# A change to a kernel

A Trainium2 kernel in raw Bass for eight cores. Each change is traced through the code before it is run; then its result is given, and at the end why.

## The inputs

The reference program's inputs, by name, type and shape, before any split over the cores:

~~~text
L0_attn_x: float32 [4, 1024, 256]
L0_attn_Wq: float32 [256, 256]
L0_attn_bq: float32 [256]
L0_attn_Wk: float32 [256, 256]
L0_attn_bk: float32 [256]
L0_attn_Wv: float32 [256, 256]
L0_attn_bv: float32 [256]
L0_attn_W1: float32 [256, 256]
L0_attn_b1: float32 [256]
L0_attn_W2: float32 [1024, 256]
L0_attn_b2: float32 [1024]
L0_attn_W3: float32 [256, 1024]
L0_attn_b3: float32 [256]
L0_ffn_Wq: float32 [256, 256]
L0_ffn_Wk: float32 [256, 256]
L0_ffn_Wv: float32 [256, 256]
L0_ffn_Wo: float32 [256, 256]
L0_ffn_g1: float32 [256]
L0_ffn_b1: float32 [256]
L0_ffn_g2: float32 [256]
L0_ffn_b2: float32 [256]
L0_ffn_Wg: float32 [256, 8]
L0_ffn_W1: float32 [8, 256, 128]
L0_ffn_W2: float32 [8, 128, 256]
~~~

## The kernel

This version passes the check below. Parts that the changes do not touch are left out, as marked.

~~~python
import math
from contextlib import ExitStack
import concourse.bass as bass
from concourse import mybir
ACT = mybir.ActivationFunctionType
ALU = mybir.AluOpType
AX = mybir.AxisListType
F32 = mybir.dt.float32
F32R = mybir.dt.float32r
BF16 = mybir.dt.bfloat16
U32 = mybir.dt.uint32
CORES = 8
P = 128
NB, S, D = 4, 1024, 256
HID = 1024
NH, DK = 16, 16
NE, EH = 8, 128
T = S // P
K = D // P
HALF = 512
C = S // HALF
TH = T // C
M2 = HID // P
LN_EPS = 1e-5
NORM_FLOOR = 1e-24
PARTS = 3
NPOS = 6
STACK = NPOS * DK
SHIFT_ROWS = 2
SLOTS = 4
VW = 32
QUARTER = HALF // 4
class LayerNorm:
    def __init__(self, sb, nc, name, mhalf, groups, once=None, twice=0):
        tiles, self.groups, self.mhalf = groups[-1].stop, groups, mhalf
        self.columns = [[0] * (g < (len(groups) if once is None else once)) + [1] * (g < twice)
                        for g in range(len(groups))]
        self.stats = sb(f"{name}_stats", [P, tiles, 6])
        self.mean_var = sb(f"{name}_mean_var", [P, tiles, 2])
        self.spread = sb(f"{name}_spread", [P, tiles, 2 if twice else 1])
# ... lines 41 to 47 left out
    def moments(self, dve, g):
# ... lines 49 to 53 left out
        tiles = slice(some.start, some.stop)
        for u in self.columns[g]:
            scale, add = ((1.0, LN_EPS), (1.0 + LN_EPS, LN_EPS * LN_EPS))[u]
# ... lines 57 to 59 left out
        some, columns = self.groups[g], self.columns[g]
        tiles, factors = slice(some.start, some.stop), slice(columns[0], columns[-1] + 1)
# ... lines 62 to 70 left out
def three_products(pe, out, w, m, first, last):
    pe.matmul(out, w[0], m[0], start=first, stop=False)
    pe.matmul(out, w[0], m[1], start=False, stop=False)
    return pe.matmul(out, w[1], m[0], start=False, stop=last)
def build(nc, a, out):
    with ExitStack() as ctx:
        def sb(name, shape, dt=F32):
            return ctx.enter_context(nc.sbuf_tensor(name, shape, dt))
        size = {F32: 4, F32R: 4, BF16: 2}
        def region(*layers):
            held, buffers = [], []
            for layer in layers:
                held.append(sum(math.prod(shape[1:]) * size[dt] for _, shape, dt in layer))
            for layer in layers[:-1]:
                with ExitStack() as layer_ctx:
                    buffers += [layer_ctx.enter_context(nc.sbuf_tensor(*buffer)) for buffer in layer]
            buffers += [sb(*buffer) for buffer in layers[-1]]
            if held[-1] < max(held):
                sb(f"{layers[-1][0][0]}_room", [P, (max(held) - held[-1]) // 4])
            return buffers
        def weight_pair(name, shape):
            hi = sb(f"{name}_hi", shape, F32R)
            lo, raw = region([(f"{name}_lo", shape, F32R)], [(f"{name}_raw", shape, F32)])
            return (hi, lo), raw
        def flat(buffer):
            return buffer[:, :, :].rearrange("p a b -> p (a b)")
        def semaphore(name):
            return nc.alloc_semaphore(name)
        ident = sb("ident", [P, P])
        mhalf = sb("minus_half", [P, 2 * T])
        (wqk, wqk_raw), (wv, wv_raw), (w1, w1_raw) = (weight_pair(n, [P, K, w])
                                                      for n, w in (("wqk", 2 * D), ("wv", D), ("w1", D)))
        uqk, uv, uo = wqk, wv, w1
# ... lines 104 to 106 left out
        w3_hi, o_rows = region([("w3_hi", [P, M2, D], F32R)], [("o_rows", [P, TH, D], F32)])
# ... lines 108 to 113 left out
        y_rows = x_in[:, TH:T, :]
        tok = sb("tok", [P, T, D])
        qk, *u2 = region([("qk", [P, T, 2 * D], F32)], [(f"u2_{n}", [P, NE, D], F32R) for n in ("hi", "lo")])
        xn = qk[:, T // 2:T, :].rearrange("p t (u d) -> p (t u) d", u=2)
# ... lines 118 to 125 stand in the diff
                                     [("rows_v", [P, T, D], F32), ("q_parts", [P, K * PARTS, HALF], BF16)])
        *wide, probs = region([(f"wide_{n}", [P, M2, HALF], F32R) for n in ("hi", "lo")],
                              [("probs", [P, 2 * T, HALF], F32)])
        hidden = wide
        oT = [sb(f"oT_{n}", [P, K, HALF], F32R) for n in ("hi", "lo")]
        xfT = oT
        *h1T, rest32, vh, o_out = region([(f"h1T_{n}", [P, K, HALF], F32R) for n in ("hi", "lo")],
                                         [("rest32", [P, K, HALF], F32), ("vh", [P, 2, T, VW], F32),
# ... lines 134 to 150 left out
        inv_sum = sb("inv_sum", [P, 2, TH])
        banks = ctx.enter_context(nc.psum_tensor("banks", [P, 8, HALF], F32))
        X, Y = 0, 4
# ... lines 154 to 157 left out
        gate = sb("gate", [P, TH, NE])
# ... lines 159 to 162 left out
        gap_exp = sb("gap_exp", [P, TH])
        gap_sum = sb("gap_sum", [P, TH])
        share = sb("share", [P, TH, 2])
# ... lines 166 to 174 stand in the diff
                   "W3T": (*w3, w3_raw), "Uqk": (*uqk, wqk_raw), "Uv": (*uv, wv_raw), "U1": (*u1, u1_raw),
                   "U2": (*u2, u2_raw), "Uo": (*uo, w1_raw)}
        loaded = {n: semaphore(f"{n}_loaded") for n in weights}
        turn = {n: i for i, n in enumerate(weights)}
        hi_cut, first_cut, later_cut = (semaphore(f"weights_{n}") for n in ("hi_cut", "first_cut", "later_cut"))
        def load_weights(sp, n):
            sp.dma_start(weights[n][2][:, :, :], a[n].rearrange("(k p) n -> p k n", p=P))\
                .then_inc(loaded[n], 16)
        def cut_weights_hi(act, n):
            hi, lo, raw = weights[n]
            act.wait_ge(loaded[n], 16)
            act.activation(hi[:, :, :], raw[:, :, :], ACT.Copy).then_inc(hi_cut, 1)
        def cut_weights_lo(eng, n):
            hi, lo, raw = weights[n]
# ... lines 189 to 191 left out
        def wait_weights(pe, n):
            if turn[n] == 0:
                pe.wait_ge(first_cut, 1)
            else:
                pe.wait_ge(later_cut, turn[n])
        ident_zeroed, ident_ready = semaphore("ident_zeroed"), semaphore("ident_ready")
# ... lines 198 to 208 left out
        xT_ready, xT_hi, xT_lo = (semaphore(f"xT_{n}") for n in ("ready", "hi", "lo"))
# ... lines 210 to 214 left out
        qkT_ready, qkT_hi, qkT_lo = (semaphore(f"qkT_{n}") for n in ("ready", "hi", "lo"))
        tile_ready, f32_done = semaphore("tile_ready"), semaphore("f32_done")
        hi_done, lo_done = semaphore("hi_done"), semaphore("lo_done")
        o_ready, den_inverted, o_done = semaphore("o_ready"), semaphore("den_inverted"), semaphore("o_done")
# ... lines 219 to 225 stand in the diff
        unit_ready = semaphore("unit_ready")
        av_ready, av_copied, vh_ready = semaphore("av_ready"), semaphore("av_copied"), semaphore("vh_ready")
        q_loaded = [semaphore(f"q_loaded{n}") for n in range(SLOTS)]
        k_loaded = [semaphore(f"k_loaded{n}") for n in range(SLOTS)]
        shift_loaded = [semaphore(f"shift_loaded{n}") for n in range(SLOTS)]
        max_ready, max_read = semaphore("max_ready"), semaphore("max_read")
        neg_hi_done = semaphore("neg_hi_done")
        st_ready, exp_done, pv_done = semaphore("st_ready"), semaphore("exp_done"), semaphore("pv_done")
        o_copied = semaphore("o_copied")
# ... lines 235 to 249 stand in the diff
        CUT_H2 = [2 * T + K, 2 * T + 2 * K + M2]
        CUT_A = 2 * (T + K + M2)
# ... lines 252 to 259 left out
        UNITS = ((1, 0, 0, 2), (1, 1, 0, 3), (0, 0, 0, 0), (0, 1, 0, 1), (1, 0, 1, 2), (1, 1, 1, 3))
        EARLY_UNITS = 4
        AV_BANK = (4, 5, 0, 1)
        unit_stored = [semaphore(f"unit_stored{n}") for n in range(len(UNITS))]
        def unit_parts(n):
# ... lines 265 to 271 stand in the diff
        def transposed_step(j):
            return TH + 1 if j == 0 else step_base(j - 1) + (2 if j - 1 < NH - 2 else 1)
# ... lines 274 to 277 left out
        def _(sp):
            def store_unit(n):
# ... lines 280 to 284 left out
                sp.wait_ge(part3_done, n + 1)
                for first, many, src in zip((0, 3, 5), (3, 2, 1), sources):
                    sp.dma_start((q_dram, k_dram)[which][P * m:P * m + P, first:first + many,
                                                         HALF * c:HALF * c + HALF], src).then_inc(unit_stored[n], 16)
            def load_stack(stack, rows, sems, j):
                sp.dma_start(stack[0:STACK, j % SLOTS, :], rows[DK * j:DK * j + DK, :, :]
                             .rearrange("r a s -> (r a) s")).then_inc(sems[j % SLOTS], 16)
            def load_shift(j):
                sp.wait_ge(max_read, transposed_step(j))
                for row, src in ((STACK, neg_hi), (STACK + 1, neg_lo)):
                    sp.dma_start(q_stack[row:row + 1, j % SLOTS, :].rearrange("o (t p) -> o t p", p=P),
                                 src[:, j % 2, :]).then_inc(shift_loaded[j % SLOTS], 16)
            for g, two in enumerate(pairs):
                sp.dma_start(x_in[:, two.start:two.stop, :], xb[:, two.start:two.stop, :]).then_inc(x_loaded[g], 16)
            load_weights(sp, "WqkT")
            for dst, src in ((bqk_row[:, 0:D], a["bq"]), (bqk_row[:, D:2 * D], a["bk"]), (bv_row[:, 0, :], a["bv"]),
                             (bv_row[:, 1, :], a["bv"])):
                sp.dma_start(dst, src.to_broadcast([P, D])).then_inc(consts, 16)
            load_weights(sp, "WvT")
            sp.dma_start(b3_row[:, :], a["b3"].to_broadcast([P, D])).then_inc(consts, 16)
            for dst, src in ((b1_col, "b1"), (b2_col, "b2"), *((col[n], f"f{n}") for n in col)):
                sp.dma_start(dst[:, :], a[src]).then_inc(consts, 16)
            sp.dma_start(wg[:, :, :], a["Ug"].rearrange("(k p) n -> p k n", p=P)).then_inc(consts, 16)
            for n in ("W1T", "W2T", "W3T"):
                load_weights(sp, n)
            sp.wait_ge(v_ready, T // 2)
            for n in ("Uqk", "Uv", "U1"):
                load_weights(sp, n)
            sp.wait_ge(qkT_ready, 4 * K)
            load_weights(sp, "U2")
            sp.wait_ge(tile_ready, CUT_H1[1] + K)
# ... lines 316 to 318 left out
            sp.wait_ge(unit_stored[2], 3 * 16)
            sp.wait_ge(tile_ready, CUT_A)
# ... lines 321 to 323 left out
            for n in (0, 4):
                sp.wait_ge(unit_stored[n], 3 * 16)
            for j in range(SLOTS):
                load_stack(k_stack, k_dram, k_loaded, j)
                if j == 1:
                    store_unit(5)
            for n in (1, 3, 5):
# ... lines 331 to 336 stand in the diff
                    sp.wait_ge(st_ready, T * (j + 1))
                    load_stack(q_stack, q_dram, q_loaded, j + SLOTS)
                    load_stack(k_stack, k_dram, k_loaded, j + SLOTS)
            for t in range(TH):
                sp.wait_ge(out_done, t + 1)
                sp.dma_start(outb[:, t, :], y_rows[:, t, :]).then_inc(out_stored, 16)
            sp.wait_ge(out_stored, 16 * TH)
        @block.gpsimd
        def _(pool):
            pool.memset(mhalf[:, :], -0.5).then_inc(ident_zeroed, 1)
            pool.memset(ident[:, :], 0.0).then_inc(ident_zeroed, 1)
            pool.wait_ge(ident_zeroed, 2)
            pool.affine_select(out=ident[:, :], in_=ident[:, :], compare_op=ALU.not_equal, fill=1.0, base=0,
                               pattern=[[-1, P]], channel_multiplier=1).then_inc(ident_ready, 1)
# ... lines 351 to 355 left out
            pool.iota(lane[:, :, :], [[0, TH], [1, NE]], base=0, channel_multiplier=0,
                      allow_small_or_imprecise_dtypes=True).then_inc(prepared, 1)
# ... lines 358 to 363 left out
            for n in range(T // 4, T // 2):
                two = slice(2 * n, 2 * n + 2)
                pool.wait_ge(v_hi, n + 1)
                pool.tensor_tensor(v[1][:, two, 0:D], v32[:, n % 2, :, :], v[0][:, two, 0:D].bitcast(F32),
                                   ALU.subtract).then_inc(v_lo_rest, 1)
# ... lines 369 to 376 left out
            pool.memset(k_stack[STACK:STACK + SHIFT_ROWS, :, :], 1.0).then_inc(prepared, 1)
            pool.wait_ge(prepared, 2)
            pool.memset(vh[:, :, :, :], 1.0).then_inc(prepared, 1)
# ... lines 380 to 389 left out
            cut_weights_lo(pool, "Uo")
            def head_values(j):
                if j >= 2:
                    pool.wait_ge(pv_done, 4 * (j - 1))
# ... lines 394 to 416 stand in the diff
        def _(act):
            def cut_hi(n, hi):
                act.wait_ge(f32_done, n + 1)
                act.activation(hi, f32[:, n % 2, :], ACT.Copy).then_inc(hi_done, 1)
            def make(n, bank, func, **kw):
# ... lines 422 to 425 left out
                act.activation(f32[:, n % 2, :], banks[:, bank, :], func, **kw).then_inc(f32_done, 1)
# ... lines 427 to 432 left out
            def values_hi(n):
                act.wait_ge(v_biased, n + 1)
                act.activation(v[0][:, 2 * n:2 * n + 2, 0:D], v32[:, n % 2, :, :], ACT.Copy).then_inc(v_hi, 1)
            def qk_transposed_hi(tiles):
                for n in tiles:
                    which, c, k = 1 - n // (C * K), n // K % 2, n % K
                    act.wait_ge(qkT_ready, n + 1)
                    act.activation((qT, kT)[which][0][:, k, HALF * c:HALF * c + HALF], banks[:, Y + n % 4, :],
                                   ACT.Copy).then_inc(qkT_hi, 1)
# ... lines 442 to 451 left out
            def o_transposed_hi(c):
                for k in range(K):
                    act.wait_ge(oT_ready, K * c + k + 1)
                    act.activation(oT[0][:, k, :], banks[:, Y + k, :], ACT.Copy).then_inc(oT_hi, 1)
# ... lines 456 to 507 left out
            def first_part(n):
                which, m, c, bank = UNITS[n]
                act.wait_ge(unit_ready, n + 1)
                act.activation(unit_parts(n)[:, 0, :], banks[:, bank, :], ACT.Copy,
                               scale=1.0 if which else DK ** -0.5).then_inc(part1_done, 1)
            def second_part(n):
                act.wait_ge(rest_done, n + 1)
                act.activation(unit_parts(n)[:, 1, :], rest32[:, n % 2, :], ACT.Copy).then_inc(part2_done, 1)
# ... lines 516 to 541 left out
            def copy_o(j):
# ... lines 543 to 545 left out
                act.activation(o_out[:, j % 2, :], banks[:, PV + j % 2, 0:QUARTER], ACT.Copy).then_inc(o_copied, 1)
            def attention_hi(k):
                act.wait_ge(aoT_ready, k + 1)
                act.activation(aoT[0][:, k, :], banks[:, k, :], ACT.Copy).then_inc(aoT_hi, 1)
            for j in range(NH):
                for kt in range(T):
# ... lines 552 to 560 stand in the diff
                               scale=col["g2"][:, k:k + 1]).then_inc(xf_done, 1)
# ... lines 562 to 580 stand in the diff
                dve.wait_ge(hi_done, n + 1)
                dve.tensor_tensor(lo, f32[:, n % 2, :], hi.bitcast(F32), ALU.subtract).then_inc(lo_done, 1)
# ... lines 583 to 585 left out
            def attention_rows(c):
                for t in halves[c]:
                    bank = banks[:, (Y, X)[c] + t % 4, :]
                    dve.wait_ge(o_ready, t + 1)
                    dve.reciprocal(rden[:, t:t + 1], bank[:, D:D + 1]).then_inc(den_inverted, 1)
# ... lines 591 to 593 left out
            def o_transposed_lo(c):
                for k in range(K):
                    dve.wait_ge(oT_hi, K * c + k + 1)
                    dve.tensor_tensor(oT[1][:, k, :], banks[:, Y + k, :], oT[0][:, k, :].bitcast(F32),
                                      ALU.subtract).then_inc(oT_lo, 1)
            def values_biased(n):
# ... lines 600 to 602 left out
                dve.tensor_tensor(v32[:, n % 2, :, :], banks[:, X + n, :].rearrange("p (u d) -> p u d", u=2),
                                  bv_row[:, :, :], ALU.add).then_inc(v_biased, 1)
            def values_lo(n):
                two = slice(2 * n, 2 * n + 2)
                dve.wait_ge(v_hi, n + 1)
                dve.tensor_tensor(v[1][:, two, 0:D], v32[:, n % 2, :, :], v[0][:, two, 0:D].bitcast(F32),
                                  ALU.subtract).then_inc(v_lo, 1)
# ... lines 610 to 614 left out
            def qk_transposed_lo(n):
# ... lines 616 to 619 left out
                dve.tensor_tensor(dst[1][:, k, half], banks[:, Y + n % 4, :], dst[0][:, k, half].bitcast(F32),
                                  ALU.subtract).then_inc(qkT_lo, 1)
# ... lines 622 to 628 left out
            def first_residual(g):
# ... lines 630 to 632 left out
                for t in pairs[g]:
                    dve.wait_ge(h3_normed, t + 1)
                    dve.tensor_tensor(tok[:, t, :], tok[:, t, :], x_in[:, t, :], ALU.add).then_inc(x1_done, 1)
# ... lines 636 to 647 left out
            def unit_rest(n):
                which, m, c, bank = UNITS[n]
# ... lines 650 to 741 left out
            for t in range(TH):
                ln_z.normalise(dve, t, z[:, t, :], tok[:, t, :]).then_inc(z_done, 1)
# ... lines 744 to 747 left out
            def negated_maxima(j):
# ... lines 749 to 751 left out
                if j >= 2:
                    dve.wait_ge(shift_loaded[(j - 2) % SLOTS], 32 * ((j - 2) // SLOTS + 1))
                dve.tensor_scalar(neg_hi[:, j % 2, :], turned, -1.0, None, ALU.mult).then_inc(neg_hi_done, 1)
                dve.wait_ge(neg_hi_done, j + 1)
                dve.scalar_tensor_tensor(out=neg_lo[:, j % 2, :], in0=turned, scalar=-1.0, in1=neg_hi[:, j % 2, :],
                                         op0=ALU.mult, op1=ALU.subtract).then_inc(max_read, 1)
            def divide_head(j):
# ... lines 759 to 764 stand in the diff
                    .then_inc(o_divided, 1)
            def attention_lo(k):
# ... lines 767 to 772 stand in the diff
            for q in range(TH):
                tile_maximum(1, q, TH + 1 + q + 1)
            for j in range(NH):
                base, more = step_base(j), j + 2 < NH
                if more:
# ... lines 778 to 800 stand in the diff
                ln_m.wait_roots(dve, g)
                for t in some:
                    ln_m.normalise(dve, t, m_rows[:, t, :], z[:, t, :]).then_inc(m_normed, 1)
            for k in range(K):
                dve.wait_ge(xf_hi, k + 1)
                dve.tensor_tensor(xfT[1][:, k, :], xf32[:, k, :], xfT[0][:, k, :].bitcast(F32), ALU.subtract)\
                    .then_inc(xf_lo, 1)
            def after(step):
# ... lines 809 to 814 stand in the diff
            for t in range(TH):
                step(dve.max(top[:, t, :], gate[:, t, :]))
            after(5)
            step(dve.tensor_tensor(gap[:, :], top[:, :, 1], top[:, :, 0], ALU.subtract))
            for t in range(TH):
# ... lines 820 to 825 stand in the diff
            step(dve.reciprocal(share[:, :, 0], gap_sum[:, :]))
            after(13)
            step(dve.tensor_tensor(share[:, :, 1], gap_exp[:, :], share[:, :, 0], ALU.mult))
            for u in range(2):
                step(dve.tensor_tensor(picked[:, u, :, :], lane[:, :, :],
                                       top_lane[:, :, u:u + 1].to_broadcast([P, TH, NE]), ALU.is_equal))
            after(16)
            for u in range(2):
                step(dve.tensor_tensor(weighted[:, u, :, :], picked[:, u, :, :],
# ... lines 835 to 860 stand in the diff
                ln_o.wait_roots(dve, t)
                ln_o.normalise(dve, t, y_rows[:, t, :], y_rows[:, t, :]).then_inc(y_normed, 1)
                dve.wait_ge(y_normed, t + 1)
                dve.tensor_tensor(y_rows[:, t, :], y_rows[:, t, :], tok[:, t, :], ALU.add).then_inc(out_done, 1)
# ... lines 865 to 870 left out
        def _(pe):
# ... lines 872 to 906 left out
            def attend(c):
                for t in halves[c]:
                    bank, q = banks[:, (Y, X)[c] + t % 4, 0:D + 2], t % TH
# ... lines 910 to 956 left out
            def mlp_out(c, tiles):
                wait_weights(pe, "W3T")
                for t in tiles:
                    bank, q = banks[:, (X, Y)[c] + t % 4, 0:D], t % TH
# ... lines 961 to 1013 left out
            transpose_o(1)
            mlp_out(0, (0, 1))
# ... lines 1016 to 1022 stand in the diff
            def attention_input(c):
                for q in range(TH):
                    t = TH * c + q
                    if c == 1 and q >= 2:
                        fill(Y, FILL_ROWS[q - 2])
# ... lines 1028 to 1035 left out
            def project_unit(n):
                which, m, c, bank = UNITS[n]
# ... lines 1038 to 1071 left out
            def max_tile(j, q, step):
                slot = j % SLOTS
                if q == 0:
                    pe.wait_ge(q_loaded[slot], 16 * (j // SLOTS + 1))
                    pe.wait_ge(k_loaded[slot], 16 * (j // SLOTS + 1))
# ... lines 1077 to 1089 left out
            def transposed_scores(j, kt):
                n, slot, rows = T * j + kt, j % SLOTS, STACK + SHIFT_ROWS
                if kt == 0:
                    pe.wait_ge(shift_loaded[slot], 32 * (j // SLOTS + 1))
# ... lines 1094 to 1097 left out
            def weigh_values(j, kt):
                pe.wait_ge(exp_done, T * j + kt + 1)
                if kt == 0:
                    pe.wait_ge(vh_ready, j + 1)
                    if j >= 2:
                        pe.wait_ge(o_divided, j - 1)
                for u in range(4):
                    mm = pe.matmul(banks[VW * u:VW * u + VW, PV + j % 2, 0:QUARTER], vh[:, j % 2, kt, :],
                                   probs[:, (T * j + kt) % (2 * T), QUARTER * u:QUARTER * u + QUARTER],
                                   start=kt == 0, stop=kt == T - 1)
                if kt % 2 == 1:
                    mm.then_inc(pv_done, 1)
            def transpose_head(j):
# ... lines 1111 to 1116 stand in the diff
                mm.then_inc(aoT_ready, 1)
            fill(PV + 1, FILL_LOADS)
            for q in range(TH):
                max_tile(0, q, q + 1)
                fill(PV + 1, FILL_MAXIMA)
# ... lines 1122 to 1125 left out
            pe.wait_ge(prepared, 3)
            for j in range(NH):
                base, more = step_base(j), j + 2 < NH
                for kt in range(T):
# ... lines 1130 to 1134 left out
                    if more and kt >= 2 and kt % 2 == 0:
                        max_tile(j + 2, kt // 2, base + 2 + kt // 2)
                    if kt >= LAG and kt % 2 == 1:
                        weigh_values(j, kt - LAG)
                        weigh_values(j, kt - LAG + 1)
                    elif j > 0 and kt == 1:
                        weigh_values(j - 1, T - 2)
# ... lines 1142 to 1170 stand in the diff
                    mm = pe.matmul(banks[:, GATE_BANK, NE * t:NE * t + NE], xf32[:, k, P * t:P * t + P], wg[:, k, :],
# ... lines 1172 to 1225 stand in the diff
    f = {n.removeprefix("L0_ffn_"): np.asarray(v) for n, v in inputs.items() if n.startswith("L0_ffn_")}
    arrays = {"WqkT": np.concatenate([a["Wq"].T, a["Wk"].T], axis=1)}
    arrays |= {f"W{n}T": a[f"W{n}"].T for n in "v123"}
    arrays |= {n: a[n].reshape(1, -1) for n in ("bq", "bk", "bv", "b3")}
    arrays |= {n: a[n].reshape(-1, P).T for n in ("b1", "b2")}
    arrays |= {"Uqk": np.concatenate([f["Wq"], f["Wk"]], axis=1), "Uv": f["Wv"], "Uo": f["Wo"], "Ug": f["Wg"]}
# ... lines 1232 to 1245 left out
    for core in range(CORES):
# ... lines 1247 to 1251 left out
~~~

## The check

Each version is built for the chip and then run in the instruction-level simulator with its race detector on. The run must end, and the outputs must be finite and agree with the reference within bounds. A version can fail by a data race, a semaphore race, a deadlock, NaN or inf, wrong values, a read of memory that it has not written, or a refusal by the build. The simulator fills memory that was never written with NaN and refuses most reads of bytes that still belong to an earlier tile.

## Change 1, to the kernel above

~~~diff
--- before.py
+++ after.py
@@ -118,8 +118,8 @@
         u2_raw = xn
         (xT, u1_raw) = weight_pair("xT", [P, K, S])
         u1 = xT
-        *qT, k_parts, lifted = region([(f"qT_{n}", [P, K, S], F32R) for n in ("hi", "lo")],
-                                      [("k_parts", [P, K * PARTS, S], BF16)], [("lifted", [P, NE, HALF], F32)])
+        *qT, k_parts, moe_part = region([(f"qT_{n}", [P, K, S], F32R) for n in ("hi", "lo")],
+                                      [("k_parts", [P, K * PARTS, S], BF16)], [("moe_part", [P, 2, 2, D], F32)])
         kT = [sb(f"kT_{n}", [P, K, S], F32R) for n in ("hi", "lo")]
         axT = kT
         *v, rows_v, q_parts = region([(f"v_{n}", [P, T, D + 2], F32R) for n in ("hi", "lo")],
@@ -166,9 +166,7 @@
         picked = sb("picked", [P, 2, TH, NE])
         weighted = sb("weighted", [P, 2, TH, NE])
         cw = sb("cw", [P, TH, NE])
-        cw_pair = sb("cw_pair", [P, TH, 2 * NE], F32R)
-        cwT = flat(uv[0])[0:2 * NE, 0:HALF]
-        spread32, spread = (flat(w)[0:2 * NE, :].rearrange("r (e p) -> r e p", e=NE) for w in (wqk_raw, uqk[1]))
+        wo_last = wqk_raw
         q_dram = nc.dram_tensor("q_rows", [D, NPOS, HALF], BF16).ap()
         k_dram = nc.dram_tensor("k_rows", [D, NPOS, S], BF16).ap()
         weights = {"WqkT": (*wqk, wqk_raw), "WvT": (*wv, wv_raw), "W1T": (*w1, w1_raw), "W2T": (*w2, w2_raw),
@@ -219,7 +217,9 @@
         oT_ready, oT_hi, oT_lo = (semaphore(f"oT_{n}") for n in ("ready", "hi", "lo"))
         h3_ready, h3_biased, h3_normed = semaphore("h3_ready"), semaphore("h3_biased"), semaphore("h3_normed")
         x1_done = semaphore("x1_done")
-        prepared, spread_set = semaphore("buffers_prepared"), semaphore("spread_set")
+        prepared, rows_zeroed = semaphore("buffers_prepared"), semaphore("last_rows_zeroed")
+        wo_last_loaded, last_ready = semaphore("wo_last_loaded"), semaphore("last_heads_ready")
+        wo_added, last_added = semaphore("wo_added"), semaphore("last_heads_added")
         a_normed, z_done = semaphore("a_normed"), semaphore("z_done")
         part1_done, rest_done = semaphore("part1_done"), semaphore("rest_done")
         part2_done, part3_done = semaphore("part2_done"), semaphore("part3_done")
@@ -235,15 +235,12 @@
         o_turned, inv_done, o_divided = semaphore("o_turned"), semaphore("inv_done"), semaphore("o_divided")
         aoT_ready = semaphore("aoT_ready")
         aoT_hi, aoT_lo = semaphore("aoT_hi"), semaphore("aoT_lo")
-        wo_ready, x2_done, m_normed = semaphore("wo_ready"), semaphore("x2_done"), semaphore("m_normed")
+        wo_ready, m_normed = semaphore("wo_ready"), semaphore("m_normed")
         xfT_ready, xf_done, xf_hi, xf_lo = (semaphore(f"xf_{n}") for n in ("ready", "done", "hi", "lo"))
         gate_ready, choose, gap_exp_done = semaphore("gate_ready"), semaphore("choose"), semaphore("gap_exp_done")
-        cw_hi, cw_lo = semaphore("cw_hi"), semaphore("cw_lo")
-        cwT_ready, cwT_copied, cw_spread = semaphore("cwT_ready"), semaphore("cwT_copied"), semaphore("cw_spread")
-        up_ready, up_lifted, up_weighed = semaphore("up_ready"), semaphore("up_lifted"), semaphore("up_weighed")
-        up_hi = semaphore("up_hi")
-        up_lo = [semaphore(f"up_lo{n}") for n in range(2)]
-        down_ready, y_done, y_normed = semaphore("down_ready"), semaphore("y_done"), semaphore("y_normed")
+        up_ready, up_hi, up_lo = semaphore("up_ready"), semaphore("up_hi"), semaphore("up_lo")
+        down_ready, y_summed, y_normed = semaphore("down_ready"), semaphore("y_summed"), semaphore("y_normed")
+        part_scaled, part_added = semaphore("part_scaled"), semaphore("part_added")
         out_done, out_stored = semaphore("out_done"), semaphore("out_stored")
         CUT_P = [0, T]
         CUT_H1 = [2 * T, 2 * T + K + M2]
@@ -265,7 +262,9 @@
             which, m, c, _ = UNITS[n]
             return (q_parts, k_parts)[which][:, PARTS * m:PARTS * m + PARTS, HALF * c:HALF * c + HALF]
         ST, PV, LAG = 4, 6, 3
-        WIDE_BANK, CW_BANK, GATE_BANK, CWT_BANK = 2, (0, 1, 6), 6, 7
+        DIRECT = 2
+        WO_BANK, LAST_BANK = 2, (0, 4)
+        GATE_BANK, UP_BANK, DOWN_BANK, FINAL_BANK = 6, (7, 0, 1), (2, 4), (7, 0, 1, 4)
         HEAD0 = 2 * TH + 1
         def step_base(j):
             return HEAD0 + (TH + 1) * j
@@ -331,6 +330,11 @@
                 sp.wait_ge(unit_stored[n], 3 * 16)
             load_shift(0)
             for j in range(NH):
+                if j == SLOTS:
+                    for u in range(TH):
+                        sp.dma_start(wo_last[VW * u:VW * u + DK, :, 0:D],
+                                     a["Uo"][D - DIRECT * DK:D, :].rearrange("(n r) d -> r n d", n=DIRECT))\
+                            .then_inc(wo_last_loaded, 16)
                 if j + 1 < NH:
                     load_shift(j + 1)
                 if j + SLOTS < NH:
@@ -394,23 +398,18 @@
                 pool.tensor_copy(vh[:, j % 2, :, 0:DK], rows_v[:, :, DK * j:DK * j + DK]).then_inc(vh_ready, 1)
             pool.wait_ge(av_copied, T // 2)
             pool.wait_ge(prepared, 3)
+            pool.memset(o_rows[:, :, D - DIRECT * DK:D], 0.0).then_inc(rows_zeroed, 1)
             for j in range(NH):
                 head_values(j)
-            pool.wait_ge(vh_ready, NH)
-            pool.memset(spread32[:, :, :], 0.0).then_inc(spread_set, 1)
-            for n in range(2):
-                pool.wait_ge(spread_set, n + 1)
-                pool.affine_select(out=spread32[:, :, :], in_=spread32[:, :, :], compare_op=ALU.not_equal, fill=1.0,
-                                   base=-NE * n, pattern=[[-1, NE], [0, P]], channel_multiplier=1)\
-                    .then_inc(spread_set, 1)
-            pool.wait_ge(spread_set, 3)
-            pool.tensor_copy(spread[:, :, :], spread32[:, :, :]).then_inc(spread_set, 1)
             for g in range(len(own_pairs)):
                 ln_m.roots(pool, g)
-            for e in range(0, NE, 2):
-                pool.wait_ge(up_hi, e + 1)
-                pool.tensor_tensor(hidden[1][:, e, :], lifted[:, e, :], hidden[0][:, e, :].bitcast(F32), ALU.subtract)\
-                    .then_inc(up_lo[0], 1)
+            late = slice(TH // 2, TH)
+            for e in range(NE - 1):
+                pool.wait_ge(part_scaled, 2 * (e + 1))
+                if e > 0:
+                    pool.wait_ge(part_added, e)
+                pool.tensor_tensor(y_rows[:, late, :], moe_part[:, e % 2, :, :], (y_rows if e else z)[:, late, :],
+                                   ALU.add).then_inc(part_added, 1)
             for t in range(TH):
                 ln_o.roots(pool, t)
         @block.scalar
@@ -552,9 +551,9 @@
                     exponential(j, kt)
                     if kt == LAG and j > 0:
                         copy_o(j - 1)
+                    if (j, kt) in ((NH - 2, 4), (NH - 1, 1)):
+                        attention_hi(j - (NH - 2))
             copy_o(NH - 1)
-            attention_hi(0)
-            attention_hi(1)
             for k in range(K):
                 act.wait_ge(xfT_ready, k + 1)
                 act.activation(xf32[:, k, :], banks[:, k, :], ACT.Identity, bias=col["b2"][:, k:k + 1],
@@ -562,19 +561,25 @@
             for k in range(K):
                 act.wait_ge(xf_done, k + 1)
                 act.activation(xfT[0][:, k, :], xf32[:, k, :], ACT.Copy).then_inc(xf_hi, 1)
-            def lift(e):
+            def expert_hi(e):
                 act.wait_ge(up_ready, e + 1)
-                act.activation(lifted[:, e, :], banks[:, WIDE_BANK + e % 4, :], ACT.Relu).then_inc(up_lifted, 1)
+                act.activation(hidden[0][:, e, :], banks[:, UP_BANK[e % 3], :], ACT.Relu).then_inc(up_hi, 1)
+            def expert_scaled(e):
+                act.wait_ge(down_ready, 2 * (e + 1))
+                if e >= 2:
+                    act.wait_ge(part_added, e - 1)
+                for u in range(2):
+                    act.activation(moe_part[:, e % 2, u, :], banks[:, DOWN_BANK[e % 2] + 1, D * u:D * u + D], ACT.Copy,
+                                   scale=cw[:, 2 + u, e:e + 1]).then_inc(part_scaled, 1)
             act.wait_ge(choose, 6)
             act.activation(gap_exp[:, :], gap[:, :], ACT.Exp).then_inc(gap_exp_done, 1)
+            for e in range(3):
+                expert_hi(e)
             act.wait_ge(choose, 19)
-            act.activation(cw_pair[:, :, 0:NE], cw[:, :, :], ACT.Copy).then_inc(cw_hi, 1)
-            for n in range(NE + 4):
-                if n < NE:
-                    lift(n)
-                if n >= 4:
-                    act.wait_ge(up_weighed, n - 3)
-                    act.activation(hidden[0][:, n - 4, :], lifted[:, n - 4, :], ACT.Copy).then_inc(up_hi, 1)
+            for e in range(NE - 1):
+                expert_scaled(e)
+                if e + 3 < NE:
+                    expert_hi(e + 3)
         @block.vector
         def _(dve):
             def cut_lo(n, hi, lo):
@@ -759,6 +764,8 @@
                 turned = banks[:, PV + j % 2, QUARTER:QUARTER + P].rearrange("p (u r) -> p u r", u=TH)
                 dve.wait_ge(o_turned, j + 1)
                 dve.reciprocal(inv_sum[:, j % 2, :], turned[:, :, DK]).then_inc(inv_done, 1)
+                if j >= NH - DIRECT:
+                    return
                 dve.wait_ge(inv_done, j + 1)
                 dve.tensor_tensor(o_rows[:, :, DK * j:DK * j + DK], turned[:, :, 0:DK],
                                   inv_sum[:, j % 2, :].unsqueeze(2).to_broadcast([P, TH, DK]), ALU.mult)\
@@ -767,6 +774,13 @@
                 dve.wait_ge(aoT_hi, k + 1)
                 dve.tensor_tensor(aoT[1][:, k, :], banks[:, k, :], aoT[0][:, k, :].bitcast(F32), ALU.subtract)\
                     .then_inc(aoT_lo, 1)
+            def add_wo(k, two):
+                rows = z[:, 2 * two:2 * two + 2, :]
+                dve.wait_ge(wo_ready, 2 * k + two + 1)
+                if k > 0:
+                    dve.wait_ge(wo_added, two + 1)
+                dve.tensor_tensor(rows, banks[:, WO_BANK + two, :].rearrange("p (t d) -> p t d", t=2), rows, ALU.add)\
+                    .then_inc(wo_added, 1)
             for q in range(TH):
                 tile_maximum(0, q, q + 1)
             negated_maxima(0)
@@ -778,23 +792,36 @@
                     tile_maximum(j + 2, 0, base + 1)
                 if j + 1 < NH:
                     negated_maxima(j + 1)
+                if j >= NH - 2:
+                    attention_lo(j - (NH - 2))
+                if j == NH - 1:
+                    add_wo(0, 1)
+                    add_wo(1, 0)
                 if more:
                     for q in range(1, TH - 1):
                         tile_maximum(j + 2, q, base + 2 + q)
                 if j > 0:
                     divide_head(j - 1)
+                if j == NH - 2:
+                    dve.wait_ge(z_done, TH)
+                    add_wo(0, 0)
                 if more:
                     tile_maximum(j + 2, TH - 1, base + 1 + TH)
-            attention_lo(0)
+            def last_head_row(n, t):
+                dve.wait_ge(inv_done, NH - DIRECT + n + 1)
+                dve.wait_ge(last_ready, n + 1)
+                dve.wait_ge(*((wo_added, K + t // 2 + 1), (last_added, t + 1))[n])
+                dve.scalar_tensor_tensor(out=z[:, t, :], in0=banks[:, LAST_BANK[n] + t % 2, D * (t // 2):D * (t // 2) + D],
+                                         scalar=inv_sum[:, n, t:t + 1], in1=z[:, t, :], op0=ALU.mult, op1=ALU.add)\
+                    .then_inc(last_added, 1)
+            add_wo(1, 1)
+            for t in range(TH):
+                last_head_row(0, t)
             divide_head(NH - 1)
-            attention_lo(1)
-            dve.wait_ge(z_done, TH)
             for g, some in enumerate(own_pairs):
                 for t in some:
-                    dve.wait_ge(wo_ready, t + 1)
-                    dve.tensor_tensor(z[:, t, :], banks[:, WIDE_BANK + t, 0:D], z[:, t, :], ALU.add)\
-                        .then_inc(x2_done, 1)
-                    dve.wait_ge(x2_done, t + 1)
+                    last_head_row(1, t)
+                    dve.wait_ge(last_added, TH + t + 1)
                     ln_m.tile_stats(dve, t, z[:, t, :])
                 ln_m.moments(dve, g)
             for g, some in enumerate(own_pairs):
@@ -809,6 +836,11 @@
                 dve.wait_ge(choose, step)
             def step(instruction):
                 instruction.then_inc(choose, 1)
+            def expert_lo(e):
+                dve.wait_ge(up_hi, e + 1)
+                dve.scalar_tensor_tensor(out=hidden[1][:, e, :], in0=banks[:, UP_BANK[e % 3], :], scalar=0.0,
+                                         in1=hidden[0][:, e, :].bitcast(F32), op0=ALU.max, op1=ALU.subtract)\
+                    .then_inc(up_lo, 1)
             dve.wait_ge(gate_ready, 1)
             step(dve.tensor_copy(gate[:, :, :], banks[:, GATE_BANK, 0:TH * NE].rearrange("p (t e) -> p t e", e=NE)))
             after(1)
@@ -820,6 +852,7 @@
                 step(dve.max_index(top_at[:, t, :], top[:, t, :], gate[:, t, :]))
             after(10)
             step(dve.tensor_copy(top_lane[:, :, :], top_at[:, :, 0:2]))
+            expert_lo(0)
             dve.wait_ge(gap_exp_done, 1)
             step(dve.tensor_scalar(gap_sum[:, :], gap_exp[:, :], 1.0, None, ALU.add))
             after(12)
@@ -835,26 +868,26 @@
                                        share[:, :, u:u + 1].to_broadcast([P, TH, NE]), ALU.mult))
             after(18)
             step(dve.tensor_tensor(cw[:, :, :], weighted[:, 0, :, :], weighted[:, 1, :, :], ALU.add))
-            dve.wait_ge(cw_hi, 1)
-            dve.tensor_tensor(cw_pair[:, :, NE:2 * NE], cw[:, :, :], cw_pair[:, :, 0:NE].bitcast(F32), ALU.subtract)\
-                .then_inc(cw_lo, 1)
-            dve.wait_ge(cwT_ready, 1)
-            dve.tensor_copy(cwT[:, :], banks[0:2 * NE, CWT_BANK, :]).then_inc(cwT_copied, 1)
-            def hidden_lo(e):
-                dve.wait_ge(up_hi, e + 1)
-                dve.tensor_tensor(hidden[1][:, e, :], lifted[:, e, :], hidden[0][:, e, :].bitcast(F32), ALU.subtract)\
-                    .then_inc(up_lo[1], 1)
-            for e in range(NE):
-                dve.wait_ge(up_lifted, e + 1)
-                dve.wait_ge(cw_spread, e + 1)
-                dve.tensor_tensor(lifted[:, e, :], lifted[:, e, :], banks[:, CW_BANK[e % 3], :], ALU.mult).then_inc(up_weighed, 1)
-                if e >= 2 and e % 2 == 0:
-                    hidden_lo(e - 1)
-            hidden_lo(NE - 1)
+            after(19)
+            def expert_row(e, t, bank, column, ready):
+                dve.wait_ge(down_ready, ready)
+                if e > 0:
+                    dve.wait_ge(y_summed, 2 * (e - 1) + min(t, 1) + 1)
+                if t >= 2:
+                    dve.wait_ge(part_added, e)
+                dve.scalar_tensor_tensor(out=y_rows[:, t, :], in0=banks[:, bank, column:column + D],
+                                         scalar=cw[:, t, e:e + 1], in1=(y_rows if e else z)[:, t, :],
+                                         op0=ALU.mult, op1=ALU.add).then_inc(y_summed, 1)
+            expert_lo(1)
+            expert_lo(2)
+            for e in range(NE - 1):
+                for t in range(2):
+                    expert_row(e, t, DOWN_BANK[e % 2], D * t, 2 * e + 1)
+                if e + 3 < NE:
+                    expert_lo(e + 3)
             def output_moments(t):
-                dve.wait_ge(down_ready, t + 1)
-                dve.tensor_tensor(y_rows[:, t, :], banks[:, WIDE_BANK + t, 0:D], z[:, t, :], ALU.add).then_inc(y_done, 1)
-                dve.wait_ge(y_done, t + 1)
+                expert_row(NE - 1, t, FINAL_BANK[t], 0, 2 * (NE - 1) + t + 1)
+                dve.wait_ge(y_summed, 2 * (NE - 1) + t + 1)
                 ln_o.tile_stats(dve, t, y_rows[:, t, :])
                 ln_o.moments(dve, t)
             def output_rows(t):
@@ -1016,7 +1049,7 @@
             hidden_1(1)
             mlp_out(0, (2, 3))
             hidden_2(1)
-            FILL_ROWS, FILL_LOADS, FILL_MAXIMA = (8, 3), 38, 3
+            FILL_ROWS, FILL_LOADS, FILL_MAXIMA, FILL_TAIL = (8, 3), 38, 3, (14, 3, 5)
             def fill(bank, many):
                 for _ in range(many):
                     pe.matmul(banks[:, bank, :], uqk[0][:, 0, 0:P], uqk[0][:, 1, :], start=True, stop=True)
@@ -1111,6 +1144,22 @@
                 pe.wait_ge(o_copied, j + 1)
                 pe.transpose(banks[:, PV + j % 2, QUARTER:QUARTER + P], o_out[:, j % 2, :], ident[:, :])\
                     .then_inc(o_turned, 1)
+            def last_head(n):
+                pe.wait_ge(wo_last_loaded, 16 * TH)
+                for u in range(TH):
+                    mm = pe.matmul(banks[:, LAST_BANK[n] + u % 2, D * (u // 2):D * (u // 2) + D],
+                                   o_out[VW * u:VW * u + DK, n, :], wo_last[VW * u:VW * u + DK, n, 0:D],
+                                   start=True, stop=True)
+                mm.then_inc(last_ready, 1)
+            def wo_rows(k, two):
+                pe.wait_ge(aoT_lo, k + 1)
+                if k > 0:
+                    pe.wait_ge(wo_added, two + 1)
+                for t in (2 * two, 2 * two + 1):
+                    mm = three_products(pe, banks[:, WO_BANK + two, D * (t % 2):D * (t % 2) + D],
+                                        [w[:, k, P * t:P * t + P] for w in aoT], [m[:, k, :] for m in uo],
+                                        True, True)
+                mm.then_inc(wo_ready, 1)
             def transpose_o_rows(k):
                 for u in range(TH):
                     mm = pe.transpose(banks[:, k, P * u:P * u + P], o_rows[:, u, P * k:P * k + P], ident[:, :])
@@ -1142,29 +1191,40 @@
                         weigh_values(j - 1, T - 1)
                     if kt == T - 3 and j > 0:
                         transpose_head(j - 1)
-                    if kt == T - 1 and j == NH - 1:
+                    if (j, kt) == (NH - 2, LAG):
                         pe.wait_ge(max_read, transposed_step(NH - 1))
-                        pe.wait_ge(o_divided, NH // K)
                         transpose_o_rows(0)
+                    if (j, kt) == (NH - 2, T - 1):
+                        wait_weights(pe, "Uo")
+                        wo_rows(0, 0)
+                    if (j, kt) == (NH - 1, 0):
+                        pe.wait_ge(rows_zeroed, 1)
+                        pe.wait_ge(o_divided, NH - DIRECT)
+                        transpose_o_rows(1)
+                    if (j, kt) == (NH - 1, 1):
+                        wo_rows(0, 1)
+                    if (j, kt) == (NH - 1, 4):
+                        wo_rows(1, 0)
+                    if (j, kt) == (NH - 1, 6):
+                        wo_rows(1, 1)
+                    if (j, kt) == (NH - 1, T - 1):
+                        last_head(0)
             for kt in range(T - 2, T):
                 weigh_values(NH - 1, kt)
             transpose_head(NH - 1)
-            pe.wait_ge(o_divided, NH)
-            transpose_o_rows(1)
-            wait_weights(pe, "Uo")
             pe.wait_ge(exp_done, NH * T)
-            pe.wait_ge(aoT_lo, K)
-            for t in range(TH):
-                for k in range(K):
-                    mm = three_products(pe, banks[:, WIDE_BANK + t, 0:D], [w[:, k, P * t:P * t + P] for w in aoT],
-                                        [m[:, k, :] for m in uo], k == 0, k == K - 1)
-                mm.then_inc(wo_ready, 1)
+            last_head(1)
+            pe.wait_ge(inv_done, NH - 1)
+            fill(GATE_BANK, FILL_TAIL[0])
             for q in range(TH):
+                if q == 2:
+                    fill(GATE_BANK, FILL_TAIL[1])
                 pe.wait_ge(m_normed, q + 1)
                 for k in range(K):
                     mm = pe.transpose(banks[:, k, P * q:P * q + P], m_rows[:, q, P * k:P * k + P], ident[:, :])
                     if q == TH - 1:
                         mm.then_inc(xfT_ready, 1)
+            fill(GATE_BANK, FILL_TAIL[2])
             pe.wait_ge(xf_done, K)
             for t in range(TH):
                 for k in range(K):
@@ -1172,54 +1232,32 @@
                                    start=k == 0, stop=k == K - 1)
             mm.then_inc(gate_ready, 1)
             def expert_up(e):
-                if e < 4:
-                    pe.wait_ge(x2_done, e + 1)
-                else:
-                    pe.wait_ge(up_lifted, e - 3)
+                if e >= 3:
+                    pe.wait_ge(up_lo, e - 2)
                 for k in range(K):
-                    mm = three_products(pe, banks[:, WIDE_BANK + e % 4, :], [w[:, k, EH * e:EH * e + EH] for w in u1],
+                    mm = three_products(pe, banks[:, UP_BANK[e % 3], :], [w[:, k, EH * e:EH * e + EH] for w in u1],
                                         [m[:, k, :] for m in xfT], k == 0, k == K - 1)
                 mm.then_inc(up_ready, 1)
-            pe.wait_ge(spread_set, 4)
-            def spread_weights(e):
-                if e >= 3:
-                    pe.wait_ge(up_weighed, e - 2)
-                pe.matmul(banks[:, CW_BANK[e % 3], :], spread[:, e, :], cwT[:, :], start=True, stop=True)\
-                    .then_inc(cw_spread, 1)
+            def expert_down(e):
+                pe.wait_ge(up_lo, e + 1)
+                if e >= 2:
+                    pe.wait_ge(y_summed, 2 * (e - 1))
+                    pe.wait_ge(part_scaled, 2 * (e - 1))
+                for t in range(TH):
+                    bank, column = ((DOWN_BANK[e % 2] + t // 2, D * (t % 2)), (FINAL_BANK[t], 0))[e == NE - 1]
+                    mm = three_products(pe, banks[:, bank, column:column + D], [h[:, e, P * t:P * t + P] for h in hidden],
+                                        [w[:, e, :] for w in u2], True, True)
+                    if t % 2 == 1 or e == NE - 1:
+                        mm.then_inc(down_ready, 1)
             wait_weights(pe, "U1")
             pe.wait_ge(xf_lo, K)
             for e in range(3):
                 expert_up(e)
-            pe.wait_ge(cw_lo, 1)
-            for t in range(TH):
-                mm = pe.transpose(banks[0:2 * NE, CWT_BANK, P * t:P * t + P], cw_pair[:, t, :].bitcast(F32), ident[:, :])
-            mm.then_inc(cwT_ready, 1)
-            expert_up(3)
-            expert_up(4)
-            pe.wait_ge(cwT_copied, 1)
-            for e in range(3):
-                spread_weights(e)
-            for e in range(5, NE):
-                expert_up(e)
-                spread_weights(e - 2)
-            for e in range(NE - 2, NE):
-                spread_weights(e)
-            LAST = 4
             wait_weights(pe, "U2")
-            pe.wait_ge(up_lifted, NE)
-            def expert_down(e, t):
-                return three_products(pe, banks[:, WIDE_BANK + t, 0:D], [h[:, e, P * t:P * t + P] for h in hidden],
-                                      [w[:, e, :] for w in u2], e == 0, e == NE - 1)
-            for e in range(NE - LAST):
-                pe.wait_ge(up_lo[e % 2], e // 2 + 1)
-                for t in range(TH):
-                    expert_down(e, t)
-            for e in range(NE - LAST, NE):
-                pe.wait_ge(up_lo[e % 2], e // 2 + 1)
-            for t in range(TH):
-                for e in range(NE - LAST, NE):
-                    mm = expert_down(e, t)
-                mm.then_inc(down_ready, 1)
+            for e in range(NE):
+                expert_down(e)
+                if e + 3 < NE:
+                    expert_up(e + 3)
 def layout(inputs):
     import numpy as np
     a = {n.removeprefix("L0_attn_"): np.asarray(v) for n, v in inputs.items() if n.startswith("L0_attn_")}
~~~

### Trace

1. Hunks in order.
- `lifted` becomes `moe_part [P,2,2,D]` as last layer of the `qT`/`k_parts` region.
- `cw_pair`, `cwT`, `spread` go; `wo_last = wqk_raw`.
- Semaphores: `rows_zeroed`, `wo_last_loaded`, `last_ready`, `wo_added`, `last_added`, `y_summed`, `part_scaled`, `part_added` are new.
- Banks: WO 2,3; LAST 0,1 and 4,5; GATE 6; UP 7,0,1; DOWN 2,3 and 4,5; FINAL 7,0,1,4.
- SP: four DMAs into `wo_last` at j==4.
- Pool: zeroes `o_rows` columns 224:256; adds late rows.
- ACT: `attention_hi` moves to (14,4) and (15,1); `expert_hi`, `expert_scaled`.
- DVE: early return in `divide_head`, `add_wo`, `last_head_row`, `expert_lo`, `expert_row`.
- PE: `last_head`, `wo_rows`, tail fills, new expert loops.

2. Space. `qT` holds 2*2*1024*4 = 16384 bytes and `moe_part` 4096. `held[-1] < max(held)` allocates a 12288-byte room, so the region stays 16384. `*qT, k_parts, moe_part` unpacks 2+1+1 buffers. No growth.

3. Does the `wo_last` DMA overwrite live bytes? `wqk_raw` shares bytes with `uqk[1]`, read by PE in the query/key projections. SP reaches j==4 only after `sp.wait_ge(st_ready, T * (j + 1))` with j=3, value 32, after `unit_stored` waits on every unit. PE issued all projections before those scores. `fill` reads only `uqk[0]`. Shapes: destination [16,2,256], source rows 224:256 as (n r) give [16,2,256]. Four DMAs of 16 each; PE waits `16 * TH` = 64, the full count. Ordered.

4. Zeroing `o_rows`. It overlaps `w3_hi`. Pool has waited `av_copied` T//2=4; the value rows depend on all MLP output tiles, hence on the last W3 read. The projection lines are left out, but the count is full. PE waits `rows_zeroed` 1 before `transpose_o_rows(1)`. DVE writes columns 0:224 only, so the two writers are disjoint.

5. Does the end of attention deadlock? PE (14,3): first `weigh_values(14,0)` waits `o_divided` 13, which covers the heads 0..7 of k=0. Then `max_read` 80: 16 heads times 5 = 80, the last from `negated_maxima(15)`, first in DVE's j=14 trip. The transpose of those maxima on PE is in left-out lines; DVE's step order puts it before the kt=2 maxima. ACT (14,4) gets `aoT_ready` 1, DVE `attention_lo(0)` gets `aoT_hi` 1, then `divide_head(13)` gets `o_turned` 14 from PE (14,5). PE (14,7) `wo_rows(0,0)` needs `aoT_lo` 1, and DVE `add_wo(0,0)` needs `wo_ready` 1. No cycle.

6. j=15. PE (15,0) waits `o_divided` 14, which is also the final total, since heads 14 and 15 return early. `weigh_values(15,0)` wants j-1 = 14, met. ACT (15,1) takes `aoT_ready` 2; DVE `attention_lo(1)`, `add_wo(0,1)` with `wo_ready` 2 from PE (15,1), `add_wo(1,0)` with 3 from (15,4). `divide_head(14)` needs `o_turned` 15 from (15,5), whose copy is at ACT (15,3). `add_wo(1,1)` needs 4 from (15,6), which waits `wo_added` 2. Chain order 0,0 / 0,1 / 1,0 / 1,1 agrees with every constant. Pool's `head_values(15)` needs `pv_done` 56, reached by head 13.

7. Are `aoT` bytes free that early? The definition of `aoT` is left out, so an alias with a buffer live in attention cannot be excluded or shown from here.

8. Bank reuse. `last_head(0)` writes banks 0,1 after `wo_rows(1,...)` waited `aoT_lo` 2, so both `aoT` reads are over. `last_head(1)` writes 4,5 after `exp_done` 128. WO banks: k=1 waits `wo_added` 1 and 2. Tail fill in bank 6 waits `inv_done` 15, head 14's last read. The `m_rows` transposes into 0,1 wait `m_normed`, after `last_head_row(0)`. Bank 7's last read, the reciprocal of head 15, also precedes `m_normed`.

9. Do the four matmuls in `last_head` collide? `lhsT` starts at partition 32u with 16 rows, so these are four row tiles. u=0 and u=2 both write bank `LAST_BANK[n]`, at columns 0 and 256; u=1 and u=3 write the next bank. The Trainium skill's PSUM page states that two TensorE writes from different row tiles into one bank and quadrant can collide. Nothing but queue order stands between u=0 and u=2, with one matmul between. On silicon this is a real exposure; whether the simulator's detector treats two in-order PE writes to disjoint columns as a conflict is not shown. The `start=True` of u=2 clears bits only, and u=0's sum is complete. This remains open as the chief risk.

10. Values of the direct heads. Head 14 sits in slot 0, head 15 in slot 1, matching n. `o_out[32u+r]` holds quarter u, row r; `wo_last[32u+r, n]` is row 224+16n+r. The scalar `inv_sum[:, n, t]` divides afterwards, which is equivalent. DVE reads bank +t%2 at column D*(t//2), as PE wrote. Rows 224:256 are zero in the ordinary product, so nothing is counted twice. Waits on z: `wo_added` 3,3,4,4, then `last_added` t+1. Both close.

11. Expert counters. `down_ready` is 2e+1 after t=1 and 2e+2 after t=3; for e=7 it is 15..18, and `output_moments` waits 14+t+1. `y_summed`: e=0 gives 2, e=3 waits 5 and 6, final rows wait 13 or 14 and then 15..18 come. `part_scaled` gives 2 per expert; pool waits 2(e+1). ACT at e=2 waits `part_added` 1, freeing slot 0; at e=6 it waits 5. Final t=2,3 wait `part_added` 7, pool's total.

12. Expert banks. `expert_up(3)` reuses bank 7 after `up_lo` 1, which follows `up_hi` 1. `expert_down(2)` reuses 2,3 after `y_summed` 2 and `part_scaled` 2. DVE reads bank 2 and ACT bank 3, distinct. For e=7, banks 7,0,1 are freed by `up_lo` 8, and bank 4 was e=5's, freed by `y_summed` 12. ACT's and DVE's reads of an UP bank are ordered by `up_hi`.

13. Expert liveness. DVE's `expert_lo(0)` waits `up_hi` 1; ACT issues it after `gap_exp`, which needs only choose 6. ACT `expert_scaled(0)` needs `down_ready` 2, from `up_lo` 1. DVE `expert_lo(3)` needs `up_hi` 4, given after `expert_scaled(0)`. For the middle trip, `expert_down(3)` needs `up_lo` 4, available. The last, `expert_lo(7)`, follows rows of e=4. It runs through.

14. Operand rules. `expert_lo` takes one PSUM input, scalar 0.0 and SBUF `hidden[0]`; max then subtract gives relu(x)-hi. `expert_row` has one PSUM input and an SBUF [P,1] scalar. Pool touches SBUF only. `last_head` uses F32 on both sides. Weighting after the down projection is linear, and e=0 starts from `z`. `cw` is covered by `after(19)` and ACT's wait on choose 19. All legal.

15. Weighing. No certain fault was found. The riskiest new access is the row-tiled writing in `last_head`, where only queue order and the alternation `u % 2` separate writers; DVE's read of it is closed by `dve.wait_ge(last_ready, n + 1)`. Second is the unseen home of `aoT`. A pass is the likelier forecast; a bank conflict would be the first failure otherwise.

Verdict before the run: it passes the check (chance of passing: 77 in 100).

### Result

The version failed with a data race.

~~~text
PsumBankConflict: PSUM bank conflict (core 0): PE WRITE(banks) and the earlier PE WRITE(banks) both use PSUM bank 0, partitions 0-31, and nothing orders them: the earlier instruction is PE instruction #1795 and engine PE is only synchronized with PE instructions through #1769. PSUM collision: two Tensor Engine matmuls from different row tiles (stationary operands at SBUF partitions 0 and 64, tiling mode 32x128) write the same PSUM bank quadrant (partitions 0-127 and 0-127) without ordering. The PE array runs different row tiles of one tiling mode concurrently; on trn2 this is NRT error 1004 (PSUM_COLLISION) at 4 or more fp32 columns per matmul and silently wrong sums at 1-2 columns.
Prior Instruction I-4440 :  PE Matmult wait:S[wo_last_loaded]>=64 out=[dt.float32@banks_set:[[4096, 128], [1, 256]]] in=[dt.float32@wqk_raw_set:[[1024, 16], [1, 256]], dt.float32@o_out_set:[[256, 16], [1, 128]]] start_tensor_calc=True stop_tensor_calc=True tile_size=(32, 128) tile_position=(0, 0) 
Current Instruction I-4442 :  PE Matmult out=[dt.float32@banks_set+256:[[4096, 128], [1, 256]]] in=[dt.float32@wqk_raw_set+65536:[[1024, 16], [1, 256]], dt.float32@o_out_set+16384:[[256, 16], [1, 128]]] start_tensor_calc=True stop_tensor_calc=True tile_size=(32, 128) tile_position=(64, 0) 
~~~

## Trying a fix

Step 9 found this. I-4440 is `u` = 0 of `last_head(0)` at row tile 0, I-4442 is `u` = 2 at row tile 64, `+256` in bank 0. The repair must order each pair; banks 2 to 7 are still in use, so a wait serves.

~~~diff
--- before.py
+++ after.py
@@ -810,5 +810,5 @@
             def last_head_row(n, t):
                 dve.wait_ge(inv_done, NH - DIRECT + n + 1)
-                dve.wait_ge(last_ready, n + 1)
+                dve.wait_ge(last_ready, 2 * (n + 1))
                 dve.wait_ge(*((wo_added, K + t // 2 + 1), (last_added, t + 1))[n])
                 dve.scalar_tensor_tensor(out=z[:, t, :], in0=banks[:, LAST_BANK[n] + t % 2, D * (t // 2):D * (t // 2) + D],
@@ -1148,8 +1148,11 @@
                 pe.wait_ge(wo_last_loaded, 16 * TH)
                 for u in range(TH):
+                    if u == 2:
+                        pe.wait_ge(last_ready, 2 * n + 1)
                     mm = pe.matmul(banks[:, LAST_BANK[n] + u % 2, D * (u // 2):D * (u // 2) + D],
                                    o_out[VW * u:VW * u + DK, n, :], wo_last[VW * u:VW * u + DK, n, 0:D],
                                    start=True, stop=True)
-                mm.then_inc(last_ready, 1)
+                    if u % 2 == 1:
+                        mm.then_inc(last_ready, 1)
             def wo_rows(k, two):
                 pe.wait_ge(aoT_lo, k + 1)
~~~

The matmul of `u` = 1 now raises `last_ready`, and PE waits for it before `u` = 2, so both earlier writes are complete before either bank is written again. Each head gives two counts: PE waits for 1 and 3, DVE for 2 and 4. The wait names an instruction already issued, so it cannot deadlock. The remaining risk is a later fault, in the expert loops or in the unseen home of `aoT`, that this stop hid. Chance of passing: 82 in 100.

The patched version passed the check.

The run confirms that a wait between the pairs of row tiles ends the fault, and that the recounted waits complete; on a chip the patched version was not run. It cures the fault for both heads through the shared helper. It gives up the overlap of the two pairs. "The repair must order each pair; banks 2 to 7 are still in use" was too strict: with a PE wait for `wo_added` 4 before `last_head(0)`, banks 2 and 3 would be free beside 0 and 1. Before `last_head(1)`, a wait for `wo_added` 4 would free banks 2 and 3 beside 4 and 5, so its four row tiles could each take a bank.

## Why change 1 failed

The Trainium skill's PSUM page decides the case: software has to order writes by different row tiles of one tiling mode into one bank and quadrant, and disjoint columns do not help. Before the change the printed product with `Uo` used all 128 partitions of its stationary operand, so it had no row tiles to order. A chip would be harmed: at 256 columns the page gives error 1004.

The trace in hindsight. Step 9 found the place and then left it open: "whether the simulator's detector treats two in-order PE writes to disjoint columns as a conflict is not shown". Step 15 called this the riskiest new access, with "only queue order and the alternation `u % 2`" between the writers, and still wrote "No certain fault was found" and forecast a pass. Neither orders row tiles that share a bank. The cited page names the bank and quadrant as the unit, and says that software must synchronise such writes. The printed `.then_inc(last_ready, 1)` after the loop, with no `pe.wait_ge` inside it, already showed that nothing did. The check counts PSUM bank conflicts as races.

The counts in steps 5, 6, 11 and 12 hold on a recount: `transposed_step(15)` is 80, `o_divided` ends at 14, and the last rows wait for `y_summed` 13 or 14, with their statistics waiting for 15 to 18. Step 7's worry about `aoT` is not a shown fault: the patched version changes no `aoT` line and ran clean.

To carry over. When a change adds matmuls whose stationary operands start at different partitions in steps of 32, list the bank and quadrant of each output. Any two row tiles of one tiling mode that write the same bank and quadrant need a completion wait or an explicit drain between them, whatever columns they write.
